# A change to a kernel

A Trainium2 kernel in raw Bass. Each change is traced through the code before it is run; then its result is given, and at the end why.

## The inputs

From the reference program:

~~~python
kernel_name = 'mk_vit_tower_d1_tok_img512_r4_b901d8'
~~~

The reference program's inputs, by name, type and shape:

~~~text
x: float32 [4, 3, 224, 224]
L0_tok_W: float32 [128, 48]
L0_tok_b: float32 [128]
L0_tok_cls: float32 [1, 1, 128]
L0_attn_Wq: float32 [128, 128]
L0_attn_bq: float32 [128]
L0_attn_Wk: float32 [128, 128]
L0_attn_bk: float32 [128]
L0_attn_Wv: float32 [128, 128]
L0_attn_bv: float32 [128]
L0_attn_Wa: float32 [1, 128]
L0_attn_ba: float32 [1]
L0_attn_Wb: float32 [1, 128]
L0_attn_bb: float32 [1]
L0_attn_cwq: float32 [128, 1, 4]
L0_attn_cbq: float32 [128]
L0_attn_cwk: float32 [128, 1, 4]
L0_attn_cbk: float32 [128]
L0_attn_cwv: float32 [128, 1, 4]
L0_attn_cbv: float32 [128]
L0_attn_norm_w: float32 [128]
L0_attn_Wg: float32 [128, 128]
L0_attn_bg: float32 [128]
L0_attn_Wo: float32 [128, 128]
L0_attn_bo: float32 [128]
L0_ffn_gfc1_w: float32 [128, 128]
L0_ffn_gfc1_b: float32 [128]
L0_ffn_gfc2_w: float32 [8, 128]
L0_ffn_gfc2_b: float32 [8]
L0_ffn_W1: float32 [512, 128]
L0_ffn_b1: float32 [512]
L0_ffn_W2: float32 [128, 512]
L0_ffn_b2: float32 [128]
L0_ffn_ln_g: float32 [128]
L0_ffn_ln_b: float32 [128]
L0_ffn_tv_W1: float32 [8, 512, 128]
L0_ffn_tv_b1: float32 [8, 512]
L0_ffn_tv_W2: float32 [8, 128, 512]
L0_ffn_tv_b2: float32 [8, 128]
L0_ffn_tv_ln_g: float32 [8, 128]
L0_ffn_tv_ln_b: float32 [8, 128]
~~~

## The kernel

This version passes the check below. Parts that the changes do not touch are left out, as marked.

~~~python
import concourse.bass as bass
from concourse import mybir
from contextlib import ExitStack
F32 = mybir.dt.float32
BF16 = mybir.dt.bfloat16
ALU = mybir.AluOpType
ACT = mybir.ActivationFunctionType
AX = mybir.AxisListType
NB = 4
IMG, PATCH = 224, 4
GRID = IMG // PATCH
TOK = GRID * GRID + 1
D = 128
C = 128
STEPS = -(-TOK // C)
# ... lines 16 to 21 left out
EPS = 1e-5
# ... lines 23 to 29 left out
def need(engine, semaphore, value):
    if not isinstance(value, int) or value > 0:
        engine.wait_ge(semaphore, value)
def apart(engine):
    engine.nop(nofuse=True)
def vit_tower(nc, x, tok_WT, tok_b, tok_cls, WqT, bq, WkT, bk, WvT, bv, WaT, ba, WbT, bb, cwqT, cbq, cwkT, cbk,
# ... lines 36 to 38 left out
    with ctx:
        def sb(name, shape, dt=F32):
            return ctx.enter_context(nc.sbuf_tensor(name, shape, dt))
        def sem(name):
            return ctx.enter_context(nc.semaphore(name))
        ident = sb("ident", [D, D])
# ... lines 45 to 50 left out
        ones = sb("ones", [D, D])
        half_neg = sb("half_neg", [D, 4])
# ... lines 53 to 57 left out
        Wo_T = sb("Wo_T", [D, D])
        gfc1_T = sb("gfc1_T", [D, D])
        gfc1_bc = sb("gfc1_bc", [D, 1])
        bo_rows = sb("bo_rows", [D, D])
        h1buf = sb("h1buf", [D, NB, STEPS, C])
# ... lines 63 to 79 left out
        kvg = [tile(NB * 3 * D, NB, 3 * D) for _ in range(2)]
        gate_kept = tile(NB * D, NB, D)
        kT = [tile(NB * D, NB, D) for _ in range(2)]
        qT = [tile(NB * D, NB, D) for _ in range(2)]
        decay = tile(NB * C, NB, C)
# ... lines 85 to 94 left out
        X = [tile(NB * C, NB, C) for _ in range(2)]
        state = tile(NB * D, NB, D)
# ... lines 97 to 100 left out
        sq = tile(NB * D, NB, D)
        sq_q = tile(NB * D, NB, D)
        sq_o = tile(NB * D, NB, D)
        og = tile(NB * D, NB, D)
        ogT = tile(NB * D, NB, D)
        hn = tile(NB * D, NB, D)
        hnT = tile(NB * D, NB, D)
        relu_h = tile(NB * D, NB, D)
        gate_sum = tile(NB * D, NB, D)
        attention_end = offset[0]
        stats1 = sb("stats1", [D, NB, 6])
        mv1 = sb("mv1", [D, NB, 2])
# ... lines 113 to 117 left out
        ab = sb("ab", [D, 8])
        ssk = sb("ssk", [D, NB])
# ... lines 120 to 125 left out
        qn2e = [sb(f"qn2e{i}", [D, NB]) for i in range(2)]
        glast = sb("glast", [1, NB])
        gs = [sb(f"gs{i}", [D, 8]) for i in range(2)]
        so2 = sb("so2", [D, NB])
        ovar = sb("ovar", [D, NB])
        oscale = sb("oscale", [D, NB])
        stats2 = sb("stats2", [D, NB, 6])
        mv2 = sb("mv2", [D, NB, 2])
        var2e = sb("var2e", [D, NB])
        rstd2 = sb("rstd2", [D, NB])
        bank = [ctx.enter_context(nc.psum_tensor(f"bank{i}", [D, 512], F32)) for i in range(8)]
        blk_ps, X_ps, small_ps = bank[0], bank[2], bank[7]
        def by4(t):
            return t[:, :].rearrange("p (b c) -> p b c", b=NB)
# ... lines 140 to 174 left out
        h0_kept = sem("h0_kept")
        h0_biased = sem("h0_biased")
        stats1_done = sem("stats1_done")
        mv1_ready = sem("mv1_ready")
        var1e_ready = sem("var1e_ready")
# ... lines 180 to 187 left out
        kvg_ready = sem("kvg_ready")
# ... lines 189 to 194 left out
        qT_ready = sem("qT_ready")
        kT_ps = sem("kT_ps")
        kT_ready = sem("kT_ready")
# ... lines 198 to 204 stand in the diff
        cneg_ready = sem("cneg_ready")
        knorm_ready = sem("knorm_ready")
        vsum_ready = sem("vsum_ready")
# ... lines 208 to 215 left out
        sqq_ready = sem("sqq_ready")
        qq_ps = sem("qq_ps")
        qn2_ready = sem("qn2_ready")
        g_ps = sem("g_ps")
# ... lines 220 to 235 left out
        Zn_ready = sem("Zn_ready")
        qm_ps = sem("qm_ps")
        QMs_ready = sem("QMs_ready")
        pz_ps = sem("pz_ps")
# ... lines 240 to 246 stand in the diff
        og_ready = sem("og_ready")
        ogT_ps = sem("ogT_ps")
        ogT_ready = sem("ogT_ready")
        wo_ps = sem("wo_ps")
        h1_ready = sem("h1_ready")
        stats2_done = sem("stats2_done")
        mv2_ready = sem("mv2_ready")
        var2e_ready = sem("var2e_ready")
        rstd2_ready = sem("rstd2_ready")
        hn_ready = sem("hn_ready")
        hnT_ps = sem("hnT_ps")
        hnT_ready = sem("hnT_ready")
        gf_ps = sem("gf_ps")
        relu_ready = sem("relu_ready")
        gate_summed = sem("gate_summed")
        ln2_kept = sem("ln2_kept")
# ... lines 263 to 267 left out
        def on(j, lag):
            return not isinstance(j, int) or 0 <= j + lag < STEPS
# ... lines 270 to 281 left out
        LE, LF, LI, LC, LH = 2, 1, 0, -1, -2
# ... lines 283 to 309 left out
        def _(act):
# ... lines 311 to 313 left out
            def body(j, par):
                p = 1 - par
                def kvg_out(b):
                    if on(j, LF):
                        s = j + LF
# ... lines 319 to 327 left out
                        nc.scalar.activation(kvg[p][:, b, :], bank[4 - b % 2][:, 0:384], ACT.Silu).then_inc(kvg_ready, 1)
                kvg_out(0)
                kvg_out(1)
                if on(j, LC):
                    s = j + LC
                    act.wait_ge(z_ps, s + 1)
# ... lines 334 to 344 stand in the diff
                    act.wait_ge(xt_ready, s + 1)
                    nc.scalar.copy(h1buf[:, :, bass.ds(s, 1), :].rearrange("p b s c -> p b (s c)"), by4(bank[1])).then_inc(h0_kept, 1)
                kvg_out(2)
                if on(j, LC):
                    s = j + LC
                    act.wait_ge(qm_ps, s + 1)
                    act.wait_ge(gs_ready, s + 1)
                    need(act, o_ready, s)
                    for b in range(NB):
# ... lines 354 to 371 stand in the diff
                    act.wait_ge(Y5ps_done, s + 1)
                    for r in (0, 64):
                        ins = nc.scalar.copy(Y[par][r + 32:r + 64, :, r:r + 32], by32(bank[1])[r + 32:r + 64])
                    ins.then_inc(Y5_ready, 1)
                    act.wait_ge(Xps_done, 6 * s + 5)
# ... lines 377 to 397 stand in the diff
        def _(pool):
            nc.gpsimd.memset(ones[:, :], 1.0).then_inc(ones_set, 1)
            nc.gpsimd.memset(masks[:, :, :], 1.0).then_inc(ones_set, 1)
            nc.gpsimd.memset(half_neg[:, :], -0.5)
# ... lines 402 to 404 left out
            nc.gpsimd.affine_select(out=ident[:, :], in_=ones[:, :], pattern=[[-1, D]], compare_op=ALU.is_equal,
                                    fill=0.0, base=0, channel_multiplier=1).then_inc(con, 1)
            pool.wait_ge(con, 1)
            nc.gpsimd.affine_select(out=ident0[:, :], in_=ident[:, :], pattern=[[1, D]], compare_op=ALU.is_gt,
                                    fill=0.0, base=0, channel_multiplier=0)
            for b in range(NB):
                nc.gpsimd.tensor_copy(ident4[:, b, :], ident[:, :])
                nc.gpsimd.tensor_copy(ident_bf[:, b, :], ident[:, :])
            nc.gpsimd.affine_select(out=mask_1[:, :], in_=ones[:, 0:KX], pattern=[[1, KX]], compare_op=ALU.is_equal,
                                    fill=0.0, base=-(PIX + 1), channel_multiplier=0)
            nc.gpsimd.affine_select(out=mask_x[:, :], in_=ones[:, 0:KX], pattern=[[1, KX]], compare_op=ALU.not_equal,
                                    fill=0.0, base=-(PIX + 1), channel_multiplier=0)
            sel = ((selA, 3, 2), (selB, 1, 0))
            for t, low, high in sel:
                nc.gpsimd.affine_select(out=t[:, 0:64], in_=ones[0:TAPS, 0:64], pattern=[[0, 64]],
                                        compare_op=ALU.is_equal, fill=0.0, base=-low, channel_multiplier=1)
                nc.gpsimd.affine_select(out=t[:, 64:128], in_=ones[0:TAPS, 0:64], pattern=[[0, 64]],
                                        compare_op=ALU.is_equal, fill=0.0, base=-high, channel_multiplier=1)
            nc.gpsimd.affine_select(out=onehot2.rearrange("p (h c) -> p h c", h=2), in_=ones[0:1, :].rearrange("p (h c) -> p h c", h=2),
                                    pattern=[[0, 2], [1, 64]], compare_op=ALU.is_equal, fill=0.0, base=-(PIX + 1), channel_multiplier=0)
            nc.gpsimd.affine_select(out=onehot1, in_=ones[0:1, :], pattern=[[1, D]],
# ... lines 426 to 447 left out
            def body(j, par):
                p = 1 - par
                if on(j, LE):
                    s = j + LE
                    need(pool, xs_ready, s - 1)
                    need(pool, h0_ps, s - 1)
                    apart(pool)
                    nc.gpsimd.tensor_copy(xt[par][0:KX, :, :], xc[:, :, bass.ds(s * C, C)]).then_inc(xt_ready, 1)
                if on(j, LE):
                    s = j + LE
                    if not isinstance(s, int) or s > 0:
                        pool.wait_ge(xs_ready, s)
                        need(pool, q_ps, s - 1)
                        need(pool, xs_shifted, s - 1)
                        apart(pool)
# ... lines 463 to 468 stand in the diff
                    need(pool, rstd1_ready, s)
                    apart(pool)
                    nc.gpsimd.tensor_scalar(var1e[:, :], mv1[:, :, 1], EPS, None, ALU.add).then_inc(var1e_ready, 1)
                    pool.wait_ge(var1e_ready, s + 1)
                    need(pool, rmask_done, s)
                    nc.gpsimd.tensor_tensor(rstd1[:, :], var1e[:, :], half_neg[:, :], ALU.pow).then_inc(rstd1_ready, 1)
                    pool.wait_ge(rstd1_ready, s + 1)
                    need(pool, rb_ps, s)
                    nc.gpsimd.tensor_tensor(rmat, mask_x[:, :].unsqueeze(1).broadcast_to([D, NB, KX]),
                                            rstd1[:, :].unsqueeze(2).broadcast_to([D, NB, KX]), ALU.mult).then_inc(rmask_done, 1)
                    pool.wait_ge(rmask_done, s + 1)
                    nc.gpsimd.tensor_tensor(rmat, rmat, mask_1[:, :].unsqueeze(1).broadcast_to([D, NB, KX]),
                                            ALU.add).then_inc(rmat_ready, 1)
                if on(j, LF):
                    s = j + LF
# ... lines 484 to 505 stand in the diff
                    need(pool, og_ready, s)
                    nc.gpsimd.tensor_tensor(oscale[:, :], ovar[:, :], half_neg[:, :], ALU.pow).then_inc(oscale_ready, 1)
                if on(j, LF):
                    s = j + LF
# ... lines 510 to 513 left out
                    nc.gpsimd.tensor_tensor(cdecay, decay, cneg[:, :].unsqueeze(2).broadcast_to([D, NB, C]),
                                            ALU.mult).then_inc(cdecay_ready, 1)
                if on(j, LH):
                    s = j + LH
                    pool.wait_ge(relu_ready, s + 1)
                    need(pool, gate_summed, s)
                    n = LAST if isinstance(s, int) and s == STEPS - 1 else C
                    nc.gpsimd.tensor_tensor(gate_sum[:, :, 0:n], gate_sum[:, :, 0:n], relu_h[:, :, 0:n],
                                            ALU.add).then_inc(gate_summed, 1)
                if on(j, LI):
                    s = j + LI
                    pool.wait_ge(kvg_ready, NB * (s + 1))
                    need(pool, og_ready, s)
                    apart(pool)
                    nc.gpsimd.tensor_copy(gate_kept, kvg[par][:, :, 2 * D:3 * D]).then_inc(gate_ready, 1)
                if on(j, LE):
                    s = j + LE
                    pool.wait_ge(h0_kept, s + 1)
                    h = h1buf[:, :, bass.ds(s, 1), :].rearrange("p b s c -> p b (s c)")
# ... lines 533 to 547 stand in the diff
        def _(dve):
            done = [0]
# ... lines 550 to 559 left out
            step_done(nc.vector.tensor_reduce(wsum[0:KX, :], We[0:KX, :], AX.X, ALU.add))
            step_done(nc.vector.tensor_scalar(wmean[0:KX, :], wsum[0:KX, :], 1.0 / D, None, ALU.mult))
            step_done(nc.vector.memset(Wc, 0.0))
            step_done(nc.vector.tensor_scalar(Wc[0:KX, :], We[0:KX, :], wmean[0:KX, :], None, ALU.subtract))
            step_done(nc.vector.tensor_scalar(Wo_T[:, :], nat[:, 0, :], nw_col, None, ALU.mult))
            step_done(nc.vector.tensor_copy(gfc1_T[:, :], nat[:, 1, :]))
# ... lines 566 to 573 left out
            for dst, taps in ((SA, bank[0]), (SB, bank[1])):
                step_done(nc.vector.tensor_tensor(dst[:, 0:256], taps[:, 0:256], fold[:, 0:256], ALU.mult))
                dst_q = dst[:, 386:514] if dst is SA else dst[:, 384:512]
                step_done(nc.vector.tensor_tensor(dst_q, taps[:, 256:384], fold[:, 384:512], ALU.mult))
# ... lines 578 to 588 left out
            nc.vector.memset(state, 0.0)
# ... lines 590 to 592 left out
            def body(j, par):
                p = 1 - par
                def new_blocks(k):
                    if not on(j, LI):
                        return
                    s = j + LI
                    dve.wait_ge(blk_ps_done, 6 * s + k)
                    need(dve, Xps_done, 6 * (s - 1) + k)
                    if k == 6:
                        nc.vector.tensor_copy(N6[64:128], by64(blk_ps)[64:128]).then_inc(blk_ready, 1)
                    elif k == 5:
                        for r in (32, 96):
                            ins = nc.vector.tensor_copy(N5[r:r + 32], by32(blk_ps)[r:r + 32])
                        ins.then_inc(blk_ready, 1)
                    else:
                        m = 1 << k
                        nc.vector.tensor_tensor(half(newblk[k], None, k, 0), by64(blk_ps).rearrange("p b (n m) -> p b n m", m=m),
                                                masks[:, k, :].unsqueeze(1).broadcast_to([D, NB, 64]).rearrange("p b (n m) -> p b n m", m=m),
                                                ALU.mult).then_inc(blk_ready, 1)
                def grow(k):
                    if not on(j, LI):
                        return
                    s = j + LI
                    dve.wait_ge(Xps_done, 6 * s + k)
                    x = half(X[par], None, k, 1)
                    nc.vector.tensor_tensor(x, by64(X_ps).rearrange("p b (n m) -> p b n m", m=1 << k), x, ALU.add).then_inc(X_ready, 1)
# ... lines 619 to 624 stand in the diff
                    dve.wait_ge(gs_ready, s + 1)
                    dve.wait_ge(vt_ready, s + 1)
                    need(dve, z_ps, s)
                    for b in range(NB):
                        ins = nc.vector.scalar_tensor_tensor(Rn[:, b, :], by4(bank[5])[:, b, :], gs[p][:, b:b + 1], vt[p][:, b, :],
# ... lines 630 to 635 stand in the diff
                    dve.wait_ge(mv2_ready, s + 1)
                    kept = ln2[:, bass.ds(s, 1), :, :].rearrange("p s b m -> p (s b) m")
                    nc.vector.tensor_copy(kept[:, :, 0], mv2[:, :, 0])
                    dve.wait_ge(rstd2_ready, s + 1)
                    nc.vector.tensor_copy(kept[:, :, 1], rstd2[:, :]).then_inc(ln2_kept, 1)
                    need(dve, hnT_ps, s)
                    for b in range(NB):
# ... lines 643 to 665 stand in the diff
                    dve.wait_ge(expo_ready, s + 1)
                    need(dve, ab_ready, s)
                    nc.vector.tensor_scalar(expo1[:, :], expo[:, :], 1.0, None, ALU.add).then_inc(expo1_ready, 1)
                    dve.wait_ge(expo1_ready, s + 1)
                    need(dve, g_ps, s)
                    nc.vector.reciprocal(ab[:, :], expo1[:, :]).then_inc(ab_ready, 1)
                new_blocks(4)
                grow(4)
                if on(j, LC):
                    s = j + LC
# ... lines 676 to 696 stand in the diff
                    need(dve, rk2_ready, s)
                    need(dve, knorm_ready, s)
                    nc.vector.tensor_scalar(kn2[:, :], ssk[:, :], 1e-24, None, ALU.max).then_inc(kn2_ready, 1)
                    dve.wait_ge(vsum_ready, s + 1)
                    need(dve, vt_ready, s)
                    nc.vector.tensor_scalar(vmean[:, :], vsum[:, :], 1.0 / D, None, ALU.mult).then_inc(vmean_ready, 1)
                    dve.wait_ge(kn2_ready, s + 1)
# ... lines 704 to 706 left out
                    nc.vector.scalar_tensor_tensor(cneg[:, :], rk2[:, :], -1.0, ab[:, 4:8], ALU.mult, ALU.mult).then_inc(cneg_ready, 1)
                if on(j, LF):
                    s = j + LF
                    dve.wait_ge(alpha_ps, s + 1)
                    need(dve, g_ps, s)
                    need(dve, cdecay_ready, s)
                    need(dve, glast_ready, s)
                    nc.vector.tensor_tensor_scan(decay.rearrange("p b c -> p (b c)"), bank[4][:, :],
                                                 ident4[:, :, :].rearrange("p b c -> p (b c)"), 0.0, ALU.mult, ALU.add).then_inc(decay_ready, 1)
                    dve.wait_ge(decay_ready, s + 1)
# ... lines 717 to 728 stand in the diff
                    dve.wait_ge(cdecay_ready, s + 1)
                    need(dve, blk_ps_done, 6 * (s - 1))
                    nc.vector.tensor_tensor(Bm[p], by4(bank[4]), cdecay, ALU.mult).then_inc(B_ready, 1)
                    dve.wait_ge(B_ready, s + 1)
                    nc.vector.tensor_tensor(pairs, Bm[p][:, :, 1:C:2], ident4[:, :, 0:C:2], ALU.mult).then_inc(pairs_ready, 1)
                    dve.wait_ge(pairs_ready, s + 1)
                    need(dve, X_reset, s - 1)
# ... lines 736 to 741 stand in the diff
                    dve.wait_ge(gate_ready, s + 1)
                    need(dve, ogT_ps, s)
                    for b in range(NB):
# ... lines 745 to 751 stand in the diff
                    dve.wait_ge(xt_ready, s + 1)
                    need(dve, q_ps, s - 1)
                    need(dve, hist_ready, s)
                    nc.vector.tensor_tensor(xs[par][0:KX, :, HIST:XW], by4(bank[1])[0:KX], xt[par][0:KX, :, :],
                                            ALU.mult).then_inc(xs_ready, 1)
                if on(j, LF):
                    s = j + LF
# ... lines 759 to 767 stand in the diff
                    ins.then_inc(kd_ready, 1)
                    dve.wait_ge(knorm_ready, s + 1)
                    dve.wait_ge(vmean_ready, s + 1)
                    need(dve, Rn_ready, s - 1)
                    for b in range(NB):
                        ins = nc.vector.tensor_scalar(vt[p][:, b, :], kvg[p][:, b, D:2 * D], vmean[:, b:b + 1], knorm[:, b:b + 1],
                                                      ALU.subtract, ALU.mult)
                    ins.then_inc(vt_ready, 1)
                    dve.wait_ge(g_ps, s + 1)
# ... lines 777 to 800 stand in the diff
        def _(pe):
            mm = nc.tensor.matmul
            tr = nc.tensor.transpose
            pe.wait_ge(con, 2)
            pe.wait_ge(pro_dve, 4)
            tr(bank[3][:, 0:D], Wc, ident[:, :]).then_inc(pro_pe, 1)
# ... lines 807 to 816 left out
            def body(j, par):
                p = 1 - par
                F_, I_, C_, H_, E_ = on(j, LF), on(j, LI), on(j, LC), on(j, LH), on(j, LE)
                s1, s0, c, h, e = j + LF, j + LI, j + LC, j + LH, j + LE
                def level_blocks(k):
                    if not I_:
                        return
                    if k <= 5:
                        pe.wait_ge(Y_ready, 5 * s0 + k)
                    else:
                        pe.wait_ge(Y5_ready, s0 + 1)
                    need(pe, blk_ready, 6 * s0 + k - 1)
                    if k >= 5:
                        apart(pe)
                    for b in range(NB):
                        if k < 5:
                            ins = mm(by64(blk_ps)[:, b], Bm[par][:, b, :], half(Y[par], b, k, 0), start=True, stop=True)
                        elif k == 5:
                            for r in (0, 64):
                                ins = mm(by32(blk_ps)[r + 32:r + 64, b], Bm[par][r:r + 32, b, r + 32:r + 64],
                                         Y[par][r:r + 32, b, r:r + 32], start=True, stop=True)
                        else:
                            ins = mm(by64(blk_ps)[64:128, b], Bm[par][0:64, b, 64:128], Y[par][0:64, b, 0:64], start=True, stop=True)
                    ins.then_inc(blk_ps_done, 1)
                def level_update(k):
# ... lines 842 to 846 left out
                    if k >= 5:
                        apart(pe)
                    if k == 5:
                        for b in range(NB):
                            for r in (0, 64):
                                ins = mm(by32(bank[1])[r + 32:r + 64, b], X[par][r + 32:r + 64, b, r + 32:r + 64],
# ... lines 853 to 856 left out
                    for b in range(NB):
                        if k < 5:
                            ins = mm(by64(X_ps)[:, b], newblk[k][:, b, :], half(X[par], b, k, 1), start=True, stop=True)
                        elif k == 5:
                            for r in (0, 64):
                                ins = mm(by32(X_ps)[r:r + 32, b], N5[r + 32:r + 64, b, :],
                                         X[par][r + 32:r + 64, b, r + 32:r + 64], start=True, stop=True)
                        else:
                            ins = mm(by64(X_ps)[0:64, b], N6[64:128, b, :], X[par][64:128, b, 64:128], start=True, stop=True)
# ... lines 866 to 868 left out
                    mm(t[:, 0:386], xs[p][:, b, HIST:XW], SA[:, 0:386], start=True, stop=False)
                    mm(t[:, 0:256], xs[p][:, b, 1:1 + C], SB[:, 0:256], start=False, stop=True).then_inc(kvg_ps, 1)
# ... lines 871 to 877 stand in the diff
                level_update(1)
                if F_:
                    pe.wait_ge(xs_ready, s1 + 1)
                    pe.wait_ge(xs_shifted, s1 + 1)
                    need(pe, B_ready, s1)
                    kvg_rows(0)
                    need(pe, P_ready, s1)
                    kvg_rows(1)
                level_blocks(2)
                if C_:
                    pe.wait_ge(Rn_ready, c + 1)
                    pe.wait_ge(X6_ready, c + 1)
# ... lines 890 to 901 stand in the diff
                    need(pe, xs_ready, e)
                    for b in range(NB):
                        ins = mm(by4(bank[1])[:, b, :], xt[par][0:KX, b, :], We[0:KX, :], start=True, stop=True)
                    ins.then_inc(h0_ps, 1)
                if F_:
# ... lines 907 to 915 stand in the diff
                level_update(3)
# ... lines 917 to 926 stand in the diff
                    mm(bank[4][:, :], SB[:, 384:512], xs[p][:, :, 1:1 + C], start=False, stop=True).then_inc(q_ps, 1)
                level_blocks(4)
                if C_:
                    pe.wait_ge(Zn_ready, c + 1)
                    pe.wait_ge(QMs_ready, c + 1)
                    for b in range(NB):
                        ins = mm(by4(bank[6])[:, b, :], Pm[p][:, b, :], Zn[:, b, :], start=True, stop=True)
# ... lines 934 to 940 stand in the diff
                if F_:
                    pe.wait_ge(kvg_ready, NB * s1 + 4)
# ... lines 943 to 955 stand in the diff
                    for b in range(NB):
                        ins = mm(small_ps[:, 8 + b:9 + b], sq_q[:, b, :], ones[:, 0:1], start=True, stop=True)
                    ins.then_inc(qq_ps, 1)
                level_update(5)
                if F_:
                    pe.wait_ge(kT_ready, s1 + 1)
                    pe.wait_ge(decay_ready, s1 + 1)
                    for b in range(NB):
                        ins = mm(by4(bank[4])[:, b, :], kT[p][:, b, :], kT[p][:, b, :], start=True, stop=True)
                    ins.then_inc(kk_ps, 1)
                if F_:
                    for b in range(NB):
# ... lines 968 to 978 stand in the diff
                    need(pe, Y5_ready, s0 + 1)
# ... lines 980 to 996 stand in the diff
def make_ffn(nc, ctx, sb, sem, work, A):
    bank, h1buf, ln2, ident, ones = A["bank"], A["h1buf"], A["ln2"], A["ident"], A["ones"]
    gate_sum, by4 = A["gate_sum"], A["by4"]
# ... lines 1000 to 1048 left out
    half_neg = A["half_neg"]
# ... lines 1050 to 1134 left out
    def mix(dve, b, e, first):
# ... lines 1136 to 1142 left out
        for t, tv, nat in ((w1T[b % 2], tv1, w1nat), (w2T[b % 2], tv2, w2nat)):
            nc.vector.scalar_tensor_tensor(t.rearrange("p a c -> p (a c)"), tv[:, ex, :, :].rearrange("p e a c -> p (e a c)"),
                                           g_all[:, b, ex], (nat[:, :, :] if first else t).rearrange("p a c -> p (a c)"),
                                           ALU.mult, ALU.add).then_inc(mix_step, 1)
    def vector(dve):
# ... lines 1148 to 1156 left out
        dve.wait_ge(A["gate_summed"], STEPS)
        nc.vector.tensor_reduce(gh[:, :], gate_sum, AX.X, ALU.add).then_inc(gh_sum, 1)
        dve.wait_ge(gh_sum, 1)
        nc.vector.tensor_scalar(ghm[:, :], gh[:, :], 1.0 / TOK, None, ALU.mult).then_inc(gh_ready, 1)
        dve.wait_ge(A["og_ready"], STEPS)
        dve.wait_ge(A["ln2_kept"], STEPS)
# ... lines 1163 to 1167 left out
        nc.vector.tensor_scalar(g_T[:, :], bank[0][0:NE, 64:64 + NB], gfc2b_col[:, :], None, ALU.add).then_inc(g_ready, 1)
# ... lines 1169 to 1173 left out
        nc.vector.tensor_tensor(b1mix[:, :, :], bank[6][:, 0:NB * FB].rearrange("p (f b) -> p b f", b=NB),
                                b1nat[:, :].unsqueeze(1).broadcast_to([D, NB, FB]), ALU.add).then_inc(b1_ready, 1)
        nc.vector.tensor_copy(b2mix, by4(bank[7])).then_inc(b2_ready, 1)
# ... lines 1177 to 1179 left out
        def body(b, g, u, par, n, nxt):
# ... lines 1181 to 1186 left out
            nc.vector.tensor_tensor(res[:, 0:n, :], by4(bank[2])[:, 0:n, :], fhnb[par][:, 0:n, :], ALU.add).then_inc(res_ready, 1)
# ... lines 1188 to 1202 left out
    def scalar(act):
        act.wait_ge(ln_ps, 1)
        nc.scalar.copy(lng_lnb[:, :, :], bank[4][:, 0:2 * D].rearrange("p (a c) -> p a c", a=2)).then_inc(ln_ready, 1)
        act.wait_ge(A["gate_summed"], STEPS)
        act.wait_ge(A["wo_ps"], STEPS)
        def cols_out(u, par, n):
            act.wait_ge(fhT_ps, u + 1)
            need(act, hid_ps, FB * (u - 1))
            nc.scalar.copy(ghT[par][:, 0:n, :], by4(bank[3])[:, 0:n, :]).then_inc(fhT_ready, 1)
        cols_out(0, 0, GROUP)
        act.wait_ge(b1_ready, 1)
        def body(b, g, u, par, n, nxt):
            for f in range(FB):
# ... lines 1216 to 1218 left out
                nc.scalar.activation(hid[f][:, 0:n * C], bank[(0, 1, 4, 5)[f]][:, 0:n * C], ACT.Relu, bias=b1mix[:, b, f:f + 1]).then_inc(hid_ready, 1)
# ... lines 1220 to 1222 left out
    def gpsimd(pool):
        pool.wait_ge(b2_ready, 1)
        pool.wait_ge(ln_ready, 1)
        def body(b, g, u, par, n, nxt):
            pool.wait_ge(fhn_ready, u + 1)
            need(pool, res_ready, u - 1)
            nc.gpsimd.tensor_tensor(fhnb[par][:, 0:n, :], fhn[par][:, 0:n, :], b2mix[:, b, :].unsqueeze(1).broadcast_to([D, n, D]), ALU.add).then_inc(fhnb_ready, 1)
            pool.wait_ge(fmv_ready, u + 1)
            apart(pool)
            nc.gpsimd.tensor_scalar(fve[:, 0:n], fmv[:, 0:n, 1], EPS, None, ALU.add).then_inc(fve_ready, 1)
            pool.wait_ge(fve_ready, u + 1)
            need(pool, nrm_ready, u)
            nc.gpsimd.tensor_tensor(frs[:, 0:n], fve[:, 0:n], half_neg[:, 0:n], ALU.pow).then_inc(frs_ready, 1)
            pool.wait_ge(nrm_ready, u + 1)
            need(pool, y_out[par], (u - par) * 8)
            nc.gpsimd.tensor_tensor(y[par][:, 0:n, :], nrm[:, 0:n, :], lng.unsqueeze(1).broadcast_to([D, n, D]), ALU.mult).then_inc(y1, 1)
            pool.wait_ge(y1, u + 1)
            nc.gpsimd.tensor_tensor(y[par][:, 0:n, :], y[par][:, 0:n, :], lnb.unsqueeze(1).broadcast_to([D, n, D]), ALU.add).then_inc(y2, 1)
            pool.wait_ge(y2, u + 1)
            apart(pool)
            nc.gpsimd.tensor_tensor(y[par][:, 0:n, :], y[par][:, 0:n, :], h1buf[:, b, bass.ds(g * GROUP, n), :], ALU.add).then_inc(y_ready, 1)
        units(pool, body)
    def tensor(pe):
        mm, tr = nc.tensor.matmul, nc.tensor.transpose
# ... lines 1247 to 1325 left out
~~~

## The check

Each version is built for the chip and then run in the instruction-level simulator with its race detector on. The run must end, and the outputs must be finite and agree with the reference within bounds. A version can fail by a data race, a semaphore race, a deadlock, NaN or inf, wrong values, a read of memory that it has not written, or a refusal by the build. The simulator fills memory that was never written with NaN and refuses most reads of bytes that still belong to an earlier tile.

## Change 1, to the kernel above

~~~diff
--- before.py
+++ after.py
@@ -198,7 +198,6 @@
         alpha_ps = sem("alpha_ps")
         decay_ready = sem("decay_ready")
         glast_ready = sem("glast_ready")
-        sqk_ready = sem("sqk_ready")
         ssk_ready = sem("ssk_ready")
         kn2_ready = sem("kn2_ready")
         rk2_ready = sem("rk2_ready")
@@ -240,7 +239,6 @@
         o_ready = sem("o_ready")
         dm_ps = sem("dm_ps")
         state_ready = sem("state_ready")
-        sqo_ready = sem("sqo_ready")
         so2_ready = sem("so2_ready")
         ovar_ready = sem("ovar_ready")
         oscale_ready = sem("oscale_ready")
@@ -334,11 +332,6 @@
                     need(act, dm_ps, s)
                     nc.scalar.copy(Zn, by4(bank[5])).then_inc(Zn_ready, 1)
                     nc.scalar.copy(X[p], ident4[:, :, :]).then_inc(X_reset, 1)
-                if on(j, LH):
-                    s = j + LH
-                    act.wait_ge(hnT_ps, s + 1)
-                    need(act, gf_ps, s)
-                    nc.scalar.copy(hnT, by4(bank[6])).then_inc(hnT_ready, 1)
                 if on(j, LE):
                     s = j + LE
                     act.wait_ge(h0_ps, s + 1)
@@ -354,18 +347,30 @@
                         ins = nc.scalar.activation(QMs[:, b, :], by4(bank[6])[:, b, :], ACT.Copy, scale=gs[p][:, b:b + 1])
                     ins.then_inc(QMs_ready, 1)
                 kvg_out(3)
-                if on(j, LH):
-                    s = j + LH
-                    act.wait_ge(gf_ps, s + 1)
-                    need(act, gate_summed, s)
-                    nc.scalar.activation(relu_h, by4(bank[5]), ACT.Relu, bias=gfc1_bc[:, 0:1]).then_inc(relu_ready, 1)
                 if on(j, LF):
                     s = j + LF
+                    act.wait_ge(kvg_ready, NB * (s + 1))
+                    need(act, kn2_ready, s)
+                    for b in range(NB):
+                        ins = nc.scalar.activation(sq[:, b, :], kvg[p][:, b, 0:D], ACT.Square, accum_out=ssk[:, b:b + 1])
+                    ins.then_inc(ssk_ready, 1)
                     act.wait_ge(q_ps, s + 1)
                     need(act, qm_ps, s - 1)
                     nc.scalar.activation(qT[p], by4(bank[4]), ACT.Silu).then_inc(qT_ready, 1)
                     act.wait_ge(kT_ps, s + 1)
                     nc.scalar.copy(kT[p], by4(bank[3])).then_inc(kT_ready, 1)
+                if on(j, LC):
+                    s = j + LC
+                    act.wait_ge(o_ready, s + 1)
+                    need(act, ovar_ready, s)
+                    for b in range(NB):
+                        ins = nc.scalar.activation(sq_o[:, b, :], o[:, b, :], ACT.Square, accum_out=so2[:, b:b + 1])
+                    ins.then_inc(so2_ready, 1)
+                if on(j, LH):
+                    s = j + LH
+                    act.wait_ge(hnT_ps, s + 1)
+                    need(act, gf_ps, s)
+                    nc.scalar.copy(hnT, by4(bank[6])).then_inc(hnT_ready, 1)
                 if on(j, LI):
                     s = j + LI
                     s = j + LI
@@ -377,21 +382,26 @@
                     for r in (0, 64):
                         ins = nc.scalar.copy(X[par][r:r + 32, :, r + 32:r + 64], by32(X_ps)[r:r + 32])
                     ins.then_inc(X5_ready, 1)
+                if on(j, LH):
+                    s = j + LH
+                    act.wait_ge(gf_ps, s + 1)
+                    need(act, gate_summed, s)
+                    nc.scalar.activation(relu_h, by4(bank[5]), ACT.Relu, bias=gfc1_bc[:, 0:1]).then_inc(relu_ready, 1)
                 if on(j, LI):
                     s = j + LI
                     act.wait_ge(Xps_done, 6 * s + 6)
                     nc.scalar.copy(X[par][0:64, :, 64:128], by64(X_ps)[0:64]).then_inc(X6_ready, 1)
+                if on(j, LC):
+                    s = j + LC
+                    act.wait_ge(ogT_ps, s + 1)
+                    need(act, wo_ps, s)
+                    nc.scalar.copy(ogT, by4(bank[5])).then_inc(ogT_ready, 1)
                 if on(j, LE):
                     s = j + LE
                     act.wait_ge(hist_ready, s + 1)
                     act.wait_ge(xs_ready, s + 1)
                     need(act, q_ps, s - 1)
                     nc.scalar.copy(xs[par][64:64 + KX, :, 1:XW], xs[par][0:KX, :, 0:XW - 1]).then_inc(xs_shifted, 1)
-                if on(j, LC):
-                    s = j + LC
-                    act.wait_ge(ogT_ps, s + 1)
-                    need(act, wo_ps, s)
-                    nc.scalar.copy(ogT, by4(bank[6])).then_inc(ogT_ready, 1)
             iterations(act, body)
             ffn["scalar"](act)
         @block.gpsimd
@@ -463,6 +473,15 @@
                         nc.gpsimd.tensor_copy(xs[par][0:KX, :, 0:HIST], xs[p][0:KX, :, C:XW]).then_inc(hist_ready, 1)
                     else:
                         nc.gpsimd.memset(xs[par][0:KX, :, 0:HIST], 0.0).then_inc(hist_ready, 1)
+                if on(j, LH):
+                    s = j + LH
+                    pool.wait_ge(mv2_ready, s + 1)
+                    need(pool, rstd2_ready, s)
+                    apart(pool)
+                    nc.gpsimd.tensor_scalar(var2e[:, :], mv2[:, :, 1], EPS, None, ALU.add).then_inc(var2e_ready, 1)
+                    pool.wait_ge(var2e_ready, s + 1)
+                    need(pool, ln2_kept, s)
+                    nc.gpsimd.tensor_tensor(rstd2[:, :], var2e[:, :], half_neg[:, :], ALU.pow).then_inc(rstd2_ready, 1)
                 if on(j, LE):
                     s = j + LE
                     pool.wait_ge(mv1_ready, s + 1)
@@ -484,22 +503,12 @@
                     pool.wait_ge(logit_ready, s + 1)
                     need(pool, expo1_ready, s)
                     nc.gpsimd.tensor_tensor(expo[:, :], euler[:, :], logit[:, :], ALU.pow).then_inc(expo_ready, 1)
-                    pool.wait_ge(kvg_ready, NB * (s + 1))
-                    need(pool, ssk_ready, s)
-                    nc.gpsimd.tensor_tensor(sq, kvg[p][:, :, 0:D], kvg[p][:, :, 0:D], ALU.mult).then_inc(sqk_ready, 1)
-                if on(j, LF):
-                    s = j + LF
+                    pool.wait_ge(qT_ready, s + 1)
+                    need(pool, qq_ps, s)
+                    nc.gpsimd.tensor_tensor(sq_q, qT[p], qT[p], ALU.mult).then_inc(sqq_ready, 1)
                     pool.wait_ge(kn2_ready, s + 1)
                     need(pool, vt_ready, s)
                     nc.gpsimd.tensor_tensor(knorm[:, :], kn2[:, :], half_pos[:, :], ALU.pow).then_inc(knorm_ready, 1)
-                    pool.wait_ge(qT_ready, s + 1)
-                    need(pool, qq_ps, s)
-                    nc.gpsimd.tensor_tensor(sq_q, qT[p], qT[p], ALU.mult).then_inc(sqq_ready, 1)
-                if on(j, LC):
-                    s = j + LC
-                    pool.wait_ge(o_ready, s + 1)
-                    need(pool, so2_ready, s)
-                    nc.gpsimd.tensor_tensor(sq_o, o, o, ALU.mult).then_inc(sqo_ready, 1)
                 if on(j, LC):
                     s = j + LC
                     pool.wait_ge(ovar_ready, s + 1)
@@ -533,15 +542,6 @@
                     apart(pool)
                     nc.gpsimd.tensor_tensor(h, h, bo_rows[:, :].unsqueeze(1).broadcast_to([D, NB, D]),
                                             ALU.add).then_inc(h0_biased, 1)
-                if on(j, LC):
-                    s = j + LC
-                    pool.wait_ge(mv2_ready, s + 1)
-                    need(pool, rstd2_ready, s)
-                    apart(pool)
-                    nc.gpsimd.tensor_scalar(var2e[:, :], mv2[:, :, 1], EPS, None, ALU.add).then_inc(var2e_ready, 1)
-                    pool.wait_ge(var2e_ready, s + 1)
-                    need(pool, ln2_kept, s)
-                    nc.gpsimd.tensor_tensor(rstd2[:, :], var2e[:, :], half_neg[:, :], ALU.pow).then_inc(rstd2_ready, 1)
             iterations(pool, body)
             ffn["gpsimd"](pool)
         @block.vector
@@ -619,6 +619,12 @@
                     dve.wait_ge(X_ready, 5 * s + k + 1)
                     nc.vector.transpose(Y[par].rearrange("p b c -> p (b c)"), X[par].rearrange("p b c -> p (b c)")).then_inc(Y_ready, 1)
                 new_blocks(1)
+                if on(j, LH):
+                    s = j + LH
+                    h = h1buf[:, :, bass.ds(s, 1), :].rearrange("p b s c -> p b (s c)")
+                    dve.wait_ge(wo_ps, s + 1)
+                    dve.wait_ge(h0_biased, s + 1)
+                    nc.vector.tensor_tensor(h, by4(bank[6]), h, ALU.add).then_inc(h1_ready, 1)
                 if on(j, LC):
                     s = j + LC
                     dve.wait_ge(km_ps, s + 1)
@@ -630,6 +636,38 @@
                                                              ALU.mult, ALU.subtract)
                     ins.then_inc(Rn_ready, 1)
                 grow(1)
+                if on(j, LH):
+                    s = j + LH
+                    h = h1buf[:, :, bass.ds(s, 1), :].rearrange("p b s c -> p b (s c)")
+                    dve.wait_ge(h1_ready, s + 1)
+                    need(dve, mv2_ready, s)
+                    apart(dve)
+                    for b in range(NB):
+                        ins = nc.vector.bn_stats(stats2[:, b, :], h[:, b, :])
+                    ins.then_inc(stats2_done, 1)
+                    dve.wait_ge(stats2_done, s + 1)
+                    need(dve, hn_ready, s)
+                    apart(dve)
+                    for b in range(NB):
+                        ins = nc.vector.bn_aggr(mv2[:, b, :], stats2[:, b, :])
+                    ins.then_inc(mv2_ready, 1)
+                new_blocks(2)
+                grow(2)
+                if on(j, LE):
+                    s = j + LE
+                    dve.wait_ge(h0_kept, s + 1)
+                    need(dve, mv1_ready, s)
+                    apart(dve)
+                    for b in range(NB):
+                        ins = nc.vector.bn_stats(stats1[:, b, :], by4(bank[1])[:, b, :])
+                    ins.then_inc(stats1_done, 1)
+                    dve.wait_ge(stats1_done, s + 1)
+                    need(dve, var1e_ready, s)
+                    apart(dve)
+                    for b in range(NB):
+                        ins = nc.vector.bn_aggr(mv1[:, b, :], stats1[:, b, :])
+                    ins.then_inc(mv1_ready, 1)
+                new_blocks(3)
                 if on(j, LH):
                     s = j + LH
                     h = h1buf[:, :, bass.ds(s, 1), :].rearrange("p b s c -> p b (s c)")
@@ -643,23 +681,6 @@
                         ins = nc.vector.tensor_scalar(hn[:, b, :], h[:, b, :], mv2[:, b, 0:1], rstd2[:, b:b + 1],
                                                       ALU.subtract, ALU.mult)
                     ins.then_inc(hn_ready, 1)
-                new_blocks(2)
-                grow(2)
-                if on(j, LE):
-                    s = j + LE
-                    dve.wait_ge(h0_kept, s + 1)
-                    need(dve, mv1_ready, s)
-                    apart(dve)
-                    for b in range(NB):
-                        ins = nc.vector.bn_stats(stats1[:, b, :], by4(bank[1])[:, b, :])
-                    ins.then_inc(stats1_done, 1)
-                    dve.wait_ge(stats1_done, s + 1)
-                    need(dve, var1e_ready, s)
-                    apart(dve)
-                    for b in range(NB):
-                        ins = nc.vector.bn_aggr(mv1[:, b, :], stats1[:, b, :])
-                    ins.then_inc(mv1_ready, 1)
-                new_blocks(3)
                 grow(3)
                 if on(j, LF):
                     s = j + LF
@@ -676,21 +697,12 @@
                     dve.wait_ge(pz_ps, s + 1)
                     dve.wait_ge(QMs_ready, s + 1)
                     need(dve, og_ready, s)
-                    need(dve, sqo_ready, s)
+                    need(dve, so2_ready, s)
                     nc.vector.tensor_tensor(o, by4(bank[6]), QMs, ALU.add).then_inc(o_ready, 1)
                 new_blocks(5)
-                if on(j, LC):
-                    s = j + LC
-                    dve.wait_ge(dm_ps, s + 1)
-                    for b in range(NB):
-                        ins = nc.vector.scalar_tensor_tensor(state[:, b, :], state[:, b, :], gs[p][:, 4 + b:5 + b], by4(bank[5])[:, b, :],
-                                                             ALU.mult, ALU.add)
-                    ins.then_inc(state_ready, 1)
                 if on(j, LF):
                     s = j + LF
-                    dve.wait_ge(sqk_ready, s + 1)
-                    need(dve, kn2_ready, s)
-                    nc.vector.tensor_reduce(ssk[:, :], sq, AX.X, ALU.add).then_inc(ssk_ready, 1)
+                    dve.wait_ge(kvg_ready, NB * (s + 1))
                     need(dve, vmean_ready, s)
                     nc.vector.tensor_reduce(vsum[:, :], kvg[p][:, :, D:2 * D], AX.X, ALU.add).then_inc(vsum_ready, 1)
                     dve.wait_ge(ssk_ready, s + 1)
@@ -717,12 +729,21 @@
                     nc.vector.tensor_tensor(glast[:, :], decay[0:1, :, C - 1], ab[0:1, 0:4], ALU.mult).then_inc(glast_ready, 1)
                 if on(j, LC):
                     s = j + LC
-                    dve.wait_ge(sqo_ready, s + 1)
-                    need(dve, ovar_ready, s)
-                    nc.vector.tensor_reduce(so2[:, :], sq_o, AX.X, ALU.add).then_inc(so2_ready, 1)
                     dve.wait_ge(so2_ready, s + 1)
                     need(dve, oscale_ready, s)
                     nc.vector.scalar_tensor_tensor(ovar[:, :], so2[:, :], 1.0 / D, qn2e[p][:, :], ALU.mult, ALU.add).then_inc(ovar_ready, 1)
+                if on(j, LF):
+                    s = j + LF
+                    dve.wait_ge(qq_ps, s + 1)
+                    need(dve, ovar_ready, s - 1)
+                    nc.vector.tensor_scalar(qn2e[p][:, :], small_ps[:, 8:12], 1e-24, EPS, ALU.max, ALU.mult).then_inc(qn2_ready, 1)
+                if on(j, LC):
+                    s = j + LC
+                    dve.wait_ge(dm_ps, s + 1)
+                    for b in range(NB):
+                        ins = nc.vector.scalar_tensor_tensor(state[:, b, :], state[:, b, :], gs[p][:, 4 + b:5 + b], by4(bank[5])[:, b, :],
+                                                             ALU.mult, ALU.add)
+                    ins.then_inc(state_ready, 1)
                 if on(j, LF):
                     s = j + LF
                     dve.wait_ge(kk_ps, s + 1)
@@ -736,6 +757,7 @@
                     nc.vector.tensor_tensor(X[p][:, :, 1:C:2], X[p][:, :, 1:C:2], pairs, ALU.add).then_inc(X_ready, 1)
                     dve.wait_ge(X_ready, 5 * s + 1)
                     nc.vector.transpose(Y[p].rearrange("p b c -> p (b c)"), X[p].rearrange("p b c -> p (b c)")).then_inc(Y_ready, 1)
+                new_blocks(6)
                 if on(j, LC):
                     s = j + LC
                     dve.wait_ge(oscale_ready, s + 1)
@@ -745,7 +767,6 @@
                         ins = nc.vector.scalar_tensor_tensor(og[:, b, :], o[:, b, :], oscale[:, b:b + 1], gate_kept[:, b, :],
                                                              ALU.mult, ALU.mult)
                     ins.then_inc(og_ready, 1)
-                new_blocks(6)
                 if on(j, LE):
                     s = j + LE
                     dve.wait_ge(rb_ps, s + 1)
@@ -759,9 +780,6 @@
                     dve.wait_ge(kq_ps, s + 1)
                     need(dve, pz_ps, s - 1)
                     nc.vector.tensor_tensor(Pm[p], by4(bank[3]), cdecay, ALU.mult).then_inc(P_ready, 1)
-                    dve.wait_ge(qq_ps, s + 1)
-                    need(dve, ovar_ready, s - 1)
-                    nc.vector.tensor_scalar(qn2e[p][:, :], small_ps[:, 8:12], 1e-24, EPS, ALU.max, ALU.mult).then_inc(qn2_ready, 1)
                     need(dve, dm_ps, s - 1)
                     for b in range(NB):
                         ins = nc.vector.tensor_scalar(kd[p][:, b, :], kvg[p][:, b, 0:D], cdecay[:, b, C - 1:C], None, ALU.mult)
@@ -777,24 +795,6 @@
                     need(dve, state_ready, s - 1)
                     need(dve, QMs_ready, s - 1)
                     nc.vector.tensor_copy(gs[p][:, :], small_ps[:, 16:24]).then_inc(gs_ready, 1)
-                if on(j, LC):
-                    s = j + LC
-                    h = h1buf[:, :, bass.ds(s, 1), :].rearrange("p b s c -> p b (s c)")
-                    dve.wait_ge(wo_ps, s + 1)
-                    dve.wait_ge(h0_biased, s + 1)
-                    nc.vector.tensor_tensor(h, by4(bank[5]), h, ALU.add).then_inc(h1_ready, 1)
-                    dve.wait_ge(h1_ready, s + 1)
-                    need(dve, mv2_ready, s)
-                    apart(dve)
-                    for b in range(NB):
-                        ins = nc.vector.bn_stats(stats2[:, b, :], h[:, b, :])
-                    ins.then_inc(stats2_done, 1)
-                    dve.wait_ge(stats2_done, s + 1)
-                    need(dve, hn_ready, s)
-                    apart(dve)
-                    for b in range(NB):
-                        ins = nc.vector.bn_aggr(mv2[:, b, :], stats2[:, b, :])
-                    ins.then_inc(mv2_ready, 1)
             iterations(dve, body)
             ffn["vector"](dve)
         @block.tensor
@@ -871,7 +871,7 @@
                 level_blocks(1)
                 if C_:
                     need(pe, state_ready, c)
-                    need(pe, h1_ready, c)
+                    need(pe, ogT_ready, c)
                     for b in range(NB):
                         ins = mm(by4(bank[5])[:, b, :], kT[p][:, b, :], state[:, b, :], start=True, stop=True)
                     ins.then_inc(km_ps, 1)
@@ -890,12 +890,6 @@
                     for b in range(NB):
                         ins = mm(by4(bank[5])[:, b, :], X[p][:, b, :], Rn[:, b, :], start=True, stop=True)
                     ins.then_inc(z_ps, 1)
-                if H_:
-                    pe.wait_ge(hn_ready, h + 1)
-                    pe.wait_ge(ogT_ready, h + 1)
-                    for b in range(NB):
-                        ins = tr(by4(bank[6])[:, b, :], hn[:, b, :], ident[:, :])
-                    ins.then_inc(hnT_ps, 1)
                 level_update(2)
                 if E_:
                     pe.wait_ge(xt_ready, e + 1)
@@ -907,9 +901,8 @@
                     pe.wait_ge(kvg_ready, NB * s1 + 1)
                     kvg_rows(2)
                 level_blocks(3)
-                if H_:
-                    pe.wait_ge(hnT_ready, h + 1)
                 if C_:
+                    need(pe, h1_ready, c)
                     for b in range(NB):
                         ins = mm(by4(bank[6])[:, b, :], qT[p][:, b, :], state[:, b, :], start=True, stop=True)
                     ins.then_inc(qm_ps, 1)
@@ -917,10 +910,6 @@
                 if F_:
                     pe.wait_ge(kvg_ready, NB * s1 + 2)
                     kvg_rows(3)
-                if H_:
-                    if C_:
-                        pe.wait_ge(Zn_ready, c + 1)
-                    mm(bank[5][:, :], gfc1_T[:, :], hnT.rearrange("p b c -> p (b c)"), start=True, stop=True).then_inc(gf_ps, 1)
                 if F_:
                     pe.wait_ge(kvg_ready, NB * s1 + 3)
                     mm(bank[4][:, :], SA[:, 386:514], xs[p][:, :, HIST:XW], start=True, stop=False)
@@ -934,7 +923,6 @@
                     ins.then_inc(pz_ps, 1)
                 level_update(4)
                 if C_:
-                    need(pe, relu_ready, h + 1)
                     for b in range(NB):
                         ins = mm(by4(bank[5])[:, b, :], kd[p][:, b, :], Zn[:, b, :], start=True, stop=True)
                     ins.then_inc(dm_ps, 1)
@@ -943,13 +931,20 @@
                     for b in range(NB):
                         ins = tr(by4(bank[3])[:, b, :], kvg[p][:, b, 0:D], ident[:, :])
                     ins.then_inc(kT_ps, 1)
-                level_blocks(5)
                 if F_:
                     pe.wait_ge(ab_ready, s1 + 1)
                     pe.wait_ge(qT_ready, s1 + 1)
                     for b in range(NB):
                         ins = mm(by4(bank[4])[:, b, :], ab[:, b:b + 1].broadcast_to([D, D]), ident0[:, :], start=True, stop=True)
                     ins.then_inc(alpha_ps, 1)
+                level_blocks(5)
+                if H_:
+                    pe.wait_ge(hn_ready, h + 1)
+                    if C_:
+                        pe.wait_ge(o_ready, c + 1)
+                    for b in range(NB):
+                        ins = tr(by4(bank[6])[:, b, :], hn[:, b, :], ident[:, :])
+                    ins.then_inc(hnT_ps, 1)
                 if F_:
                     pe.wait_ge(sqq_ready, s1 + 1)
                     need(pe, gs_ready, s1)
@@ -968,11 +963,17 @@
                         ins = mm(by4(bank[3])[:, b, :], kT[p][:, b, :], qT[p][:, b, :], start=True, stop=True)
                     ins.then_inc(kq_ps, 1)
                 level_blocks(6)
-                if C_:
-                    pe.wait_ge(og_ready, c + 1)
-                    for b in range(NB):
-                        ins = tr(by4(bank[6])[:, b, :], og[:, b, :], ident[:, :])
-                    ins.then_inc(ogT_ps, 1)
+                if H_:
+                    pe.wait_ge(hnT_ready, h + 1)
+                    if C_:
+                        pe.wait_ge(state_ready, c + 1)
+                    mm(bank[5][:, :], gfc1_T[:, :], hnT.rearrange("p b c -> p (b c)"), start=True, stop=True).then_inc(gf_ps, 1)
+                if F_:
+                    pe.wait_ge(glast_ready, s1 + 1)
+                    pe.wait_ge(qn2_ready, s1 + 1)
+                    for b in range(NB):
+                        mm(small_ps[:, 16 + b:17 + b], decay[0:1, b, :], ab[0:1, b:b + 1], start=True, stop=True)
+                    mm(small_ps[:, 20:24], ones[0:1, :], glast[:, :], start=True, stop=True).then_inc(g_ps, 1)
                 level_update(6)
                 if E_:
                     pe.wait_ge(rmat_ready, e + 1)
@@ -980,17 +981,19 @@
                     for b in range(NB):
                         ins = mm(by4(bank[1])[0:KX, b, :], rmat[:, b, :], ident[:, :], start=True, stop=True)
                     ins.then_inc(rb_ps, 1)
-                if F_:
-                    pe.wait_ge(glast_ready, s1 + 1)
-                    pe.wait_ge(qn2_ready, s1 + 1)
-                    for b in range(NB):
-                        mm(small_ps[:, 16 + b:17 + b], decay[0:1, b, :], ab[0:1, b:b + 1], start=True, stop=True)
-                    mm(small_ps[:, 20:24], ones[0:1, :], glast[:, :], start=True, stop=True).then_inc(g_ps, 1)
+                if C_:
+                    pe.wait_ge(og_ready, c + 1)
+                    pe.wait_ge(state_ready, c + 1)
+                    need(pe, relu_ready, h + 1)
+                    for b in range(NB):
+                        ins = tr(by4(bank[5])[:, b, :], og[:, b, :], ident[:, :])
+                    ins.then_inc(ogT_ps, 1)
                 if C_:
                     pe.wait_ge(ogT_ready, c + 1)
-                    pe.wait_ge(state_ready, c + 1)
-                    for b in range(NB):
-                        ins = mm(by4(bank[5])[:, b, :], ogT[:, b, :], Wo_T[:, :], start=True, stop=True)
+                    need(pe, hnT_ready, h + 1)
+                    pe.wait_ge(o_ready, c + 1)
+                    for b in range(NB):
+                        ins = mm(by4(bank[6])[:, b, :], ogT[:, b, :], Wo_T[:, :], start=True, stop=True)
                     ins.then_inc(wo_ps, 1)
             iterations(pe, body)
             ffn["tensor"](pe)
~~~

### Trace

**1. Hunks in order.**
- Semaphores: `sqk_ready` and `sqo_ready` are dropped.
- ACT: Square with `accum_out` now fills `sq`/`ssk` and `sq_o`/`so2`. The hnT copy and relu move later. The ogT copy reads bank 5 and moves before `xs_shifted`.
- Pool: the two squaring multiplies go. `sq_q` precedes `knorm`. The `var2e`/`rstd2` pair moves from C (end) to H (early).
- DVE: h1, stats2 and mv2 move from the end of C to the start of H in the next trip, and h1 reads bank 6. hn moves after `new_blocks(3)`. State, qn2 and `new_blocks(6)` are reordered, and the two reduces go.
- PE: km waits on `ogT_ready`; qm on `h1_ready`; hnT and gf move late; alpha moves before `level_blocks(5)`; g before `level_update(6)`; ogT goes to bank 5, wo to bank 6.

With `LE, LF, LI, LC, LH = 2, 1, 0, -1, -2`, trip j has e=j+2, s1=j+1, s0=j, c=j-1, h=j-2.

**2. Removed semaphores.** Does any printed wait still name them? The Pool and DVE users of both names are all deleted; `need(dve, sqo_ready, s)` became `need(dve, so2_ready, s)`. Left-out lines cannot be checked; nothing printed names either.

**3. ssk.** ACT writes `ssk[:, b:b+1]` after `kvg_ready >= NB*(s+1)`, its own four increments. The reader is kn2, behind `dve.wait_ge(ssk_ready, s + 1)`. The next overwrite needs `kn2_ready >= s`, and kn2 step s-1 followed `ssk_ready`, so both ssk and the scratch `sq` are ordered. The single increment sits on the last of four activations; ACT is a strict FIFO by the Trainium skill's tensor-engine page. For s=0 the need is skipped and nothing earlier exists. The ScalarE tables page allows an accumulator output with SBUF operands, and Square is a listed function. vsum lost its indirect cover through `sqk_ready`, but gained `dve.wait_ge(kvg_ready, NB * (s + 1))`.

**4. so2 and o.** ACT waits `o_ready s+1` and `ovar_ready s`. DVE overwrites `o` only after `so2_ready s` and `og_ready s`, covering both readers. ovar waits `so2_ready s+1`. Closed by these pairs.

**5. Bank 6, trip j=5 (c=4, h=3).** The order on PE is qm, pz, hnT, wo.
- The previous trip left wo step 3 there; DVE reads it in h1 step 3. qm has `need(pe, h1_ready, 4)`, exactly h+1.
- pz waits `QMs_ready 5`, after ACT's read of qm.
- hnT waits `hn_ready 4` and `o_ready 5`, after DVE's read of pz.
- wo waits `ogT_ready 5`, `hnT_ready 4` and `o_ready 5`.

First C trip j=1: c=0 and h=-1, so the needs of 0 are skipped, and no earlier user in the body is pending. Last trip j=STEPS+1: C is off, and hnT follows `hn_ready`, which follows h1's read. No bank conflict arises.

**6. Bank 5, same trip.** The order is km, z, dm, gf, ogT.
- km needs `ogT_ready 4`: ACT's last read of bank 5 in the prior trip. That ogT had itself waited relu and state.
- z waits `Rn_ready`; dm follows pz's `Zn_ready` wait on the same queue.
- gf waits `state_ready 5`; ogT waits `og_ready 5`, `state_ready 5` and `relu_ready 4`.

At j=STEPS+1 gf carries no state wait; could it meet the last ogT copy? PE's wo in trip STEPS already waited `ogT_ready STEPS`, so no.

**7. Banks 4 and 7.** alpha, moved up, still waits `qT_ready` after q is read; kk waits `decay_ready`. In bank 7, qq has `need(pe, gs_ready, s1)` and g waits `qn2_ready`, so DVE's reads of columns 8:12 and 16:24 never overlap those writes.

**8. qn2e slot.** ovar reads `qn2e[p]` for j-1 and qn2 writes the same slot for j+1. Now qn2 directly follows ovar on DVE, with `need(dve, ovar_ready, s - 1)` = j, which means ovar step j-1 is complete. The new value is read two trips later; DVE has by then passed `g_ps`, which followed `qn2_ready`.

**9. h1/mv2 path.** h1 waits `wo_ps h+1` and `h0_biased h+1`; bn_stats waits `h1_ready`; bn_aggr waits `stats2_done` and `hn_ready h`. The previous hn came after `rstd2_ready`, so Pool's reading of mv2 is past too. hn waits mv2 and rstd2. `rstd2` is overwritten after `ln2_kept h`; does the earlier hn still read it? `mv2_ready h+1` comes after `hn_ready h`, so that read is finished.

**10. Deadlock, front half of a trip.** DVE's h1 needs wo of the prior trip, whose PE predecessors need only prior-trip work: og, qn2, glast, rmat, relu. Pool's early rstd2 needs mv2, which DVE produces before its E wait; Pool then takes mv1. DVE's wait on `h0_kept` needs z (Rn already issued) and PE's `level_update(2)`. hn waits rstd2, which is before rmat on Pool. None of these points back.

**11. Deadlock, back half.** PE's alpha needs ab (DVE, before `new_blocks(4)`) and qT. ACT reaches qT after QMs and Square; Square needs only kvg and the prior kn2. DVE's `new_blocks(5)` waits on `level_blocks(5)`, now behind alpha; ab is ready by then. DVE's qn2 waits qq; PE reaches it past hnT (hn and o both earlier on DVE). sqq comes from Pool after qT; Pool takes knorm afterwards, so kn2 does not hold sqq. `new_blocks(6)` needs `Y5_ready`: ACT goes so2 (o done), hnT (hnT_ps done), then Y5.

gf needs hnT_ready and state, both earlier on their queues; relu follows X5, whose `level_update(5)` precedes gf on PE. og needs oscale (ovar earlier) and `gate_ready c+1`, produced one trip before. ogT follows rb, and rb does not need og. ACT's ogT comes after X6, supplied by `level_update(6)`. `xs_shifted` follows xs, which DVE issues after og and rb. No cycle.

**12. First and last trips.** At j=-1, F runs with s=0: every `need` of zero or less is skipped, g gets qn2 and glast. At j=STEPS, I is off and C, H run: gate_ready came from STEPS-1. At STEPS+1 only H runs: h1, mv2, rstd2, hn, hnT, gf, relu, gate_summed. The loop code is left out; on() guards every block.

**13. FFN hand-over.** ACT waits `gate_summed` and `wo_ps` at STEPS; DVE waits `ln2_kept STEPS`, now after the late h1. The last reads of banks 5 and 6 are still relu and the hnT copy. PE's FFN waits are left out.

**14. Legality.** h1 has one PSUM input; ogT and hnT copies go PSUM to SBUF on ACT; transposes write PSUM. No Pool operand is in PSUM.

**15. Weighing.** No fault was found in the printed lines. The riskiest new access is wo into bank 6, read by h1 a trip later; `need(pe, h1_ready, c)` before qm closes it. The remaining doubt lies in left-out lines. The forecast is a pass.

Verdict before the run: it passes the check (chance of passing: 90 in 100).

### Result

The version passed the check.

## Why change 1 passed

A near version deadlocked:

~~~text
DeadlockException: Deadlock detected!
simulate(): machine quiescent with 34 timeline(s) still parked — deadlock:
  core 0 I-109: parked on SemWait { wait: SyncWait { sync_type: semaphore, id: 223, ant_name: Some("y_ready"), wait_mode: sem_ge_imm, wait_value: Some(1), wait_reg: None }, receive_overhead_ns: 0 }
  core 0 I-1456: parked on SemWait { wait: SyncWait { sync_type: semaphore, id: 178, ant_name: Some("ovar_ready"), wait_mode: sem_ge_imm, wait_value: Some(1), wait_reg: None }, receive_overhead_ns: 35 }
[cut]
~~~

From that version to this one:

~~~diff
--- before.py
+++ after.py
@@ -728,4 +728,9 @@
                     dve.wait_ge(decay_ready, s + 1)
                     nc.vector.tensor_tensor(glast[:, :], decay[0:1, :, C - 1], ab[0:1, 0:4], ALU.mult).then_inc(glast_ready, 1)
+                if on(j, LC):
+                    s = j + LC
+                    dve.wait_ge(so2_ready, s + 1)
+                    need(dve, oscale_ready, s)
+                    nc.vector.scalar_tensor_tensor(ovar[:, :], so2[:, :], 1.0 / D, qn2e[p][:, :], ALU.mult, ALU.add).then_inc(ovar_ready, 1)
                 if on(j, LF):
                     s = j + LF
@@ -740,9 +745,4 @@
                                                              ALU.mult, ALU.add)
                     ins.then_inc(state_ready, 1)
-                if on(j, LC):
-                    s = j + LC
-                    dve.wait_ge(so2_ready, s + 1)
-                    need(dve, oscale_ready, s)
-                    nc.vector.scalar_tensor_tensor(ovar[:, :], so2[:, :], 1.0 / D, qn2e[p][:, :], ALU.mult, ALU.add).then_inc(ovar_ready, 1)
                 if on(j, LF):
                     s = j + LF
@@ -941,5 +941,6 @@
                 if H_:
                     pe.wait_ge(hn_ready, h + 1)
-                    need(pe, o_ready, h + 2)
+                    if C_:
+                        pe.wait_ge(o_ready, c + 1)
                     for b in range(NB):
                         ins = tr(by4(bank[6])[:, b, :], hn[:, b, :], ident[:, :])
~~~

The easiest place to break is DVE's own order of `ovar` and `qn2`. In trip j, `qn2` has s=j+1 and `need(dve, ovar_ready, s - 1)`, a wait for j. `ovar` of c=j-1 is the increment that brings `ovar_ready` to j. Both sit on the DVE queue, so `ovar` must be issued first. This version does that.

The near version placed the `ovar` block after `qn2` and after the state update. At j=1, `need(dve, ovar_ready, 1)` then waits for an instruction behind it on the same queue. The message shows a wait on `ovar_ready` for 1. It does not name the engine: Pool's `pool.wait_ge(ovar_ready, s + 1)` at s=0 also waits for 1. Either would hang for lack of this increment.

The rule comes from the code: a wait cannot be met by an increment queued behind it on the same engine.

The near version also had `need(pe, o_ready, h + 2)`. At j=STEPS+1, h+2=STEPS+1, while `o_ready` ends at STEPS: a second hang, not run, since the first stopped the kernel. Here `if C_:` with `pe.wait_ge(o_ready, c + 1)` drops the wait in that trip.

On a chip. No chip run of this version is shown, and a pass in the simulator leaves that open.

The trace in hindsight. The forecast was right. Step 8 came closest to the deciding place: it put `qn2` directly after `ovar` with a wait for j, but used that only to order the data. Step 11 finds `ovar` "earlier" for oscale, yet does not say that swapping the two would stop DVE on itself. Step 5 covers the other difference: its last trip has "C is off", so hnT follows `hn_ready` alone.



Steps 2, 12 and 13 rest partly on left-out lines (other uses of the names, the loop, the FFN waits). The pass settles those for the simulator only.

To carry over. When blocks of one engine's queue are reordered across pipeline lags, turn each wait on that engine's own semaphore into a number per trip and check that the matching increment stands earlier in the queue. Check also that drain-trip waits do not exceed the semaphore's final count.
